# A change to a kernel

A Trainium2 kernel in raw Bass. Each change is traced through the code before it is run; then its result is given, and at the end why.

## The inputs

The reference program's inputs, by name, type and shape:

~~~text
x: float32 [4, 1024, 256]
ctx_1024: float32 [4, 77, 256]
L0_ffn_gate_w: float32 [16, 256]
L0_ffn_gate_b: float32 [16]
L0_ffn_We1: float32 [16, 256, 128]
L0_ffn_be1: float32 [16, 128]
L0_ffn_We2: float32 [16, 128, 256]
L0_ffn_be2: float32 [16, 256]
L0_ffn_We3: float32 [16, 256, 128]
L0_ffn_be3: float32 [16, 128]
L0_ffn_ws1: float32 [256, 256]
L0_ffn_bs1: float32 [256]
L0_ffn_ws2: float32 [256, 256]
L0_ffn_bs2: float32 [256]
L0_ffn_ws3: float32 [256, 256]
L0_ffn_bs3: float32 [256]
~~~

## The kernel

This version passes the check below. Parts that the changes do not touch are left out, as marked.

~~~python
import concourse.bass as bass
from concourse import mybir
ALU = mybir.AluOpType
ACT = mybir.ActivationFunctionType
AX = mybir.AxisListType
F32 = mybir.dt.float32
BF16 = mybir.dt.bfloat16
I32 = mybir.dt.int32
P = 128
QUAD = 32
B, S, D = 4, 1024, 256
CTX = 77
KC = D // P
CH = S // QUAD
LANES = 16
CW = S // LANES
# ... lines 17 to 25 stand in the diff
TILES = B * S // P
TOK = B * S
E = 16
G = 4
I = 128
MS = 2
SLOT_TILES = (2 * TOK + E * (P - 1)) // P
SPARE_TILES = 16
RG = TOK + P
ROW = D + 2
# ... lines 36 to 41 stand in the diff
EPS = 1e-5
ROUND = 1.5 * 2.0 ** 23
GT = 8
LAG = 2
# ... lines 46 to 48 left out
def build(nc, x, ctx, gate_w, gate_b, we1, be1, we2, be2, we3, be3, ws1, bs1, ws2, bs2, ws3, bs3, out):
# ... lines 50 to 53 left out
    def sem(name):
        return nc.alloc_semaphore(name)
    cost_skew = nc.dram_tensor("cost_skew", (2 * P * RUN + 4 * LANES * CH,), F32, kind="Internal").ap()
    mask_skew = nc.dram_tensor("mask_skew", (P, 2, NT + LANES, CH), BF16, kind="Internal").ap()
    slot_rows = nc.dram_tensor("slot_rows", (E * RG + SPARE_TILES * P, ROW), F32, kind="Internal").ap()
    results = nc.dram_tensor("results", (DUMP, D), F32, kind="Internal").ap()
    top = [(nc.sbuf_base + 63) // 64 * 64]
    def size(shape, dt):
        n = 2 if dt is BF16 else 4
        for k in shape[1:]:
            n *= k
        return (n + 31) // 32 * 32
    def place(name, shape, dt=F32, at=None):
        cursor = top if at is None else at
        off = cursor[0]
        cursor[0] = off + size(shape, dt)
        assert cursor[0] <= nc.sbuf_usable_end, (name, cursor[0])
        return nc.alloc_sbuf_tensor_at(name, shape, dt, offset=off)
# ... lines 72 to 85 left out
    xk = place("xk", [P, TILES, XW])
    w13_at = top[0]
    w13 = place("w13", [P, KC, E, WD])
    w2_at = top[0]
    w2 = place("w2", [P, E, WD])
    cost = place("cost", [P, CTX, CH], at=[w2_at])
# ... lines 92 to 96 left out
    gwT = place("gwT", [P, KC, E])
    gb = place("gb", [P, E])
    fill = place("fill", [P, ROW])
    before = place("before", [P, P], BF16)
# ... lines 101 to 108 left out
    landed = place("landed", [P, 8], I32)
    fill_row = place("fill_row", [P, E], I32)
    idx = place("idx", [P, 8], I32)
    low_e = place("low_e", [P, G, G])
# ... lines 113 to 125 stand in the diff
    F = place("F", [P, NT, W])
    v_at = top[0]
    V = place("V", [P, NT + 1, W], BF16)
    A = place("A", [P, NT + 1, W], BF16)
# ... lines 130 to 147 stand in the diff
    bs2b = place("bs2b", [P, D], at=cursor)
    minus = place("minus", [P, P], BF16, at=cursor)
    bs2_part = place("bs2_part", [P, 2, D], BF16, at=cursor)
    meet = place("meet", [P, 2 * CW + 1], at=cursor)
    met = place("met", [P, 2 * CW + 1], at=cursor)
    carry = place("carry", [P, 1], at=cursor)
    cand = place("cand", [P, W], at=cursor)
    hit = place("hit", [P, W], at=cursor)
# ... lines 156 to 161 left out
    past = place("past", [P, W + 1], at=cursor)
    step1 = place("step1", [P, W], at=cursor)
    seed = place("seed", [P, W], at=cursor)
    seeds = place("seeds", [P, W], at=cursor)
    side = place("side", [P, 1], at=cursor)
    side_in = place("side_in", [P, 1], at=cursor)
    assert cursor[0] <= r_at
    zeros = place("zeros", [P, 2 * LANES * CH], at=[m_at])
    ctx_sq = place("ctx_sq", [P, KC, B, CTX], at=[m_at + 4096])
    gw = place("gw", [E, D], at=[m_at + 8192])
    mask = place("mask", [P, 2, NT, CH], BF16, at=[r_at])
# ... lines 173 to 207 left out
    assert cursor[0] <= front_end, (cursor[0], front_end)
# ... lines 209 to 214 left out
    assert cursor[0] <= prev_at
    cursor = [cursor[0]]
    back = [place(f"back{g}", [P, 4, 2, D], at=cursor) for g in range(2)]
    assert cursor[0] <= prev_at
    back += [place("back2", [P, 4, 2, D], at=[low]), place("back3", [P, 4, 2, D], at=[r_at])]
    assert low + size([P, 4, 2, D], F32) <= r_at
# ... lines 221 to 223 left out
    psD = [ps(f"psD{h}", [P, 4, P]) for h in range(2)]
    psC = [ps(f"psC{i}", [P, 512]) for i in range(2)]
    psA = [psC[c][:, 0:B * CTX] for c in range(KC)]
    psM = psD[1][:, :, :].rearrange("p a b -> p (a b)")[:, 0:B * CTX]
# ... lines 228 to 234 stand in the diff
    psB = psC[1][:, 0:D]
    psX = [psD[h][:, 0:2, :].rearrange("p a b -> p (a b)") for h in range(2)]
    psH = [psT[0][h][:, 0:2, :].rearrange("p a b -> p (a b)") for h in range(2)] + [psC[h][:, 0:2 * P] for h in range(2)]
    psY = [psT[1][h][:, 0:2, :].rearrange("p a b -> p (a b)") for h in range(2)]
    psZ = [[psT[1][j][:, :, :].rearrange("p a b -> p (a b)") for j in range(2)], [psC[j][:, :] for j in range(2)]]
# ... lines 240 to 242 left out
    def gather_bank(T):
        return ((psC[0], psC[1], spare)[T % 3] if T < GT else psC[T % 2])[:, 0:XW]
    def turned_bank(g, j):
        bank = psT[g % 2][j][0:KR, :, :].rearrange("p a b -> p (a b)").bitcast(BF16)
# ... lines 247 to 256 left out
    def load_expert(eng, regs, i, c):
        eng.reg_load(regs[c % 8], etab[0:1, bass.ds(8 * i + c, 1)])
# ... lines 259 to 263 left out
    def pipeline(eng, step):
        for c in range(-2, 15):
            step(0, c)
        with eng.Fori(1, LOOPS + 1) as i:
            for c in range(7, 15):
                step(i, c)
        for c in range(8 * LOOPS + 15, SLOT_TILES + 3):
# ... lines 271 to 279 stand in the diff
    const_ready = sem("const_ready")
    pool_step = sem("pool_step")
    dve_step = sem("dve_step")
    var_ready = sem("var_ready")
# ... lines 284 to 291 left out
    ctx_turned = sem("ctx_turned")
    ctxT_ready = sem("ctxT_ready")
# ... lines 294 to 313 left out
    parts_ready = sem("parts_ready")
# ... lines 315 to 339 left out
    mean_step = sem("mean_step")
    x_mean_step = sem("x_mean_step")
# ... lines 342 to 352 left out
    ctx_gate_read = sem("ctx_gate_read")
# ... lines 354 to 380 left out
    split_step = sem("split_step")
# ... lines 382 to 392 left out
        at = PAD + b * (QUAD * RUN - PAD) + CH * lo
        dst = bass.AP(tensor=cost_skew.tensor, offset=at, ap=[[RUN, QUAD], [HALF + 2 * PAD * b, 2], [1, (hi - lo) * CH]])
        return dst
    def raw_in(h, lo, hi):
        n = (hi - lo) * CH
        dst = raw[h:P:2, :, lo:hi, :].rearrange("p s t k -> p s (t k)")
        if h == 0:
            src = bass.AP(tensor=cost_skew.tensor, offset=PAD + lo * CH, ap=[[2 * RUN - CH, P // 2], [RUN, 2], [1, n]])
        else:
            src = bass.AP(tensor=cost_skew.tensor, offset=PAD + HALF + RUN + (lo - LANES + 1) * CH,
                          ap=[[2 * RUN + CH, P // 2], [-RUN, 2], [1, n]])
        return dst, src
    def mask_rows(b, h, lo, hi):
        dst = maskU[QUAD * b:QUAD * b + QUAD, BACK * h + lo:BACK * h + hi, :].rearrange("p i k -> p (i k)")
        n = (hi - lo) * CH
        if h == 0:
            src = bass.AP(tensor=mask_skew.tensor, offset=QUAD * b * 2 * SEG + lo * CH,
                          ap=[[4 * SEG + CH, LANES], [SEG, 2], [1, n]])
        else:
            src = bass.AP(tensor=mask_skew.tensor, offset=(QUAD * b + 1) * 2 * SEG + SEG + (lo + LANES - 1) * CH,
                          ap=[[4 * SEG - CH, LANES], [-SEG, 2], [1, n]])
        return dst, src
    def bands(t, part):
        lo, hi = PARTS[part]
        if hi == NT:
            return bass.AP(tensor=t, offset=lo * CH, ap=[[CTX * CH, P], [0, 1], [1, (CTX - 2 * lo) * CH]])
        return bass.AP(tensor=t, offset=lo * CH, ap=[[CTX * CH, P], [(CTX - hi - lo) * CH, 2], [1, (hi - lo) * CH]])
    with nc.Block() as block:
        @block.sync
        def _(sp):
# ... lines 423 to 432 stand in the diff
                dst = bass.AP(tensor=cost_skew.tensor, offset=b * (QUAD * RUN - PAD),
                              ap=[[RUN, QUAD], [HALF + 2 * PAD * b, 2], [1, PAD]])
                sp.dma_start(dst, zeros[QUAD * b:QUAD * b + QUAD, :].rearrange("p (h n) -> p h n", h=2)
                             ).then_inc(pads_zeroed, 16)
            sp.dma_start(mask_skew[:, :, NT:NT + LANES, :].rearrange("p s t k -> p s (t k)"),
                         zeros[:, 0:PAD].bitcast(BF16).rearrange("p (s n) -> p s n", s=2)).then_inc(pads_zeroed, 16)
            sp.wait_ge(pads_zeroed, 16 * (B + 1))
            for part, (lo, hi) in enumerate(PARTS):
                sp.wait_ge(cost_ready[part], 1)
                for b in range(B):
                    sp.dma_start(ends_out(b, lo, hi),
                                 ends[QUAD * b:QUAD * b + QUAD, :, lo:hi, :].rearrange("p h t k -> p h (t k)")
                                 ).then_inc(cost_out, 16)
                sp.wait_ge(cost_out, 16 * B * (part + 1))
                for h in range(2):
                    sp.dma_start(*raw_in(h, lo, hi)).then_inc(cost_in[part], 16)
# ... lines 449 to 466 left out
            for n in range(SPARE_TILES):
                sp.dma_start(slot_rows[E * RG + n * P:E * RG + (n + 1) * P, :], fill[:, :]).then_inc(spare_filled, 16)
            for part, lo in enumerate(MASK_CUTS):
                hi = NT if part == 0 else MASK_CUTS[part - 1]
                sp.wait_ge(mask_ready, part + 1)
                sp.dma_start(mask_skew[:, :, lo:hi, :].rearrange("p s t k -> p s (t k)"),
                             mask[:, :, lo:hi, :].rearrange("p s t k -> p s (t k)")).then_inc(mask_out, 16)
# ... lines 474 to 481 left out
            for e in range(E):
                sp.reg_load(sp_row[e % 4], fill_row[0:1, e:e + 1])
                at = sp.snap(sp_row[e % 4], min_val=e * RG, max_val=e * RG + TOK)
                sp.dma_start(slot_rows[bass.ds(at, P), :], fill[:, :]).then_inc(filled, 16)
            sp.wait_ge(h_ready, 2 * 4)
            sp.dma_start(b2[:, :, 0:D], be2.partition_broadcast(P)).then_inc(biases_loaded, 16)
            def load_slots(i, u):
                sp.reg_load(sp_row[u % 4], rowtab[0:1, bass.ds(8 * i + u, 1)])
                at = sp.snap(sp_row[u % 4], min_val=0, max_val=E * RG + (SPARE_TILES - 1) * P)
                sp.dma_start(xs[:, u, :], slot_rows[bass.ds(at, P), :]).then_inc(xs_loaded[u], 16)
# ... lines 492 to 520 left out
            for g in range(7):
                sp.wait_ge(combined, g + 1)
                sp.dma_start(out_rows[:, 4 * g:4 * g + 4, :], xk[:, 4 * g:4 * g + 4, 0:D]).then_inc(out_done, 16)
            for j in range(2):
                sp.wait_ge(z_used, 2 * 7 + j + 1)
                sp.dma_start(out_rows[:, 28 + 2 * j:30 + 2 * j, :], xk[:, 28 + 2 * j:30 + 2 * j, 0:D]).then_inc(out_done, 16)
# ... lines 527 to 530 left out
        def _(pool):
# ... lines 532 to 538 left out
            pool.affine_select(out=ident[:, :], in_=ident[:, :], compare_op=ALU.not_equal, fill=1.0, base=0,
                               pattern=[[-1, P]], channel_multiplier=1).then_inc(const_ready, 1)
# ... lines 541 to 545 left out
            pool.affine_select(out=before[:, :], in_=before[:, :], compare_op=ALU.is_gt, fill=0.0, base=0,
                               pattern=[[1, P]], channel_multiplier=-1).then_inc(const_ready, 1)
            pool.affine_select(out=low_e[:, :, :], in_=low_e[:, :, :], compare_op=ALU.is_gt, fill=0.0, base=0,
                               pattern=[[1, G], [-1, G]], channel_multiplier=0).then_inc(const_ready, 1)
            pool.iota(rev_e[:, :], [[-1, E]], base=E, channel_multiplier=0,
                      allow_small_or_imprecise_dtypes=True).then_inc(const_ready, 1)
            pool.iota(lanes[:, :], [[-1, 8]], base=7, channel_multiplier=0,
                      allow_small_or_imprecise_dtypes=True).then_inc(const_ready, 1)
            pool.iota(first_row[:, :], [[RG, E]], base=0, channel_multiplier=0,
                      allow_small_or_imprecise_dtypes=True).then_inc(const_ready, 1)
            for n, (lo, each) in enumerate(((0, TOK // (P // 2)), (P // 2, P // (P // 2)))):
                pool.wait_ge(const_ready, 7 + n)
                pool.iota(base_e[lo:lo + P // 2, :], [[each, E]], base=0, channel_multiplier=0,
                          allow_small_or_imprecise_dtypes=True).then_inc(const_ready, 1)
            pool.wait_ge(const_ready, 9)
            pool.iota(ids[:, :], [[2, TILES]], base=0, channel_multiplier=2 * TILES,
                      allow_small_or_imprecise_dtypes=True).then_inc(const_ready, 1)
            pool.iota(ramp[:, :], [[1, QUAD]], base=0, channel_multiplier=0,
                      allow_small_or_imprecise_dtypes=True).then_inc(ramp_ready, 1)
# ... lines 565 to 597 stand in the diff
            pool.wait_ge(cst_ready, len(PARTS))
            pool.memset(maskU[:, NT:BACK, :], 0.0).then_inc(mask_padded, 1)
            pool.wait_ge(mask_turned, 4)
            pool.iota(tile_no[:, :], [[1, SLOT_TILES]], base=0, channel_multiplier=0,
                      allow_small_or_imprecise_dtypes=True).then_inc(tables_ready, 1)
            pool.wait_ge(tables_ready, 1)
            pool.iota(tile_row[:, :], [[P, SLOT_TILES]], base=0, channel_multiplier=1,
# ... lines 605 to 644 left out
        def _(act):
            act.dma_start(gw[:, :], gate_w).then_inc(weights_loaded, 16)
            act.preload_act_table_set("natural_log_exp_and_others")
            act.wait_ge(ctx_turned, 1)
            for c in range(KC):
                act.activation(ctxT[:, c, :, :].rearrange("p b i -> p (b i)"), psA[c], ACT.Copy,
                               scale=2.0).then_inc(ctxT_ready, 1)
# ... lines 652 to 654 left out
            def copy_turned(n):
# ... lines 656 to 658 left out
                for c in range(KC):
                    ins = act.activation(xT[:, n % 2, c, :, :], psT[n % 2][c][:, :, :], ACT.Copy)
                ins.then_inc(xT_act, 1)
            def inverse_std(h):
# ... lines 663 to 666 left out
                act.activation(sm[:, 1, s], sm[:, 3, s], ACT.Exp, scale=-0.5).then_inc(std_ready, 1)
            def scaled(n):
                act.wait_ge(dist_ready, n + 1)
                act.wait_ge(norm_ready, n // 4 + 1)
                for k in range(4 * n, 4 * n + 4):
                    ins = act.activation(cost[:, :, k], psD[n % 2][:, k % 4, 0:CTX], ACT.Identity,
                                         scale=sm[:, 1, k:k + 1], bias=sm[:, 9, k:k + 1])
                ins.then_inc(dist_act, 1)
            copy_turned(0)
            act.wait_ge(gate_turned, 1)
            act.activation(gwT[:, :, :], psW, ACT.Copy).then_inc(gate_ready, 1)
            copy_turned(1)
            act.wait_ge(aa_spread, 1)
            act.activation(aa_row[:, :], psS, ACT.Copy).then_inc(row_ready, 1)
# ... lines 681 to 688 left out
            for part in range(len(PARTS)):
# ... lines 690 to 696 left out
                act.activation(r, r, ACT.Exp, scale=-0.5).then_inc(inverted, 1)
            def skewed(part):
                lo, hi = PARTS[part]
                act.wait_ge(cost_in[part], 32)
                act.activation(cst[:, lo:hi, 1:W].rearrange("p t (s k) -> p t s k", s=2),
                               raw[:, :, lo:hi, :].rearrange("p s t k -> p t s k"), ACT.Copy).then_inc(cst_ready, 1)
            def turned_rows(n):
                act.wait_ge(nat_turned, n + 1)
                if n >= 2:
                    act.wait_ge(x_gated, n - 1)
# ... lines 707 to 734 stand in the diff
            act.activation(bs2_rows[0:1, :], bs2b[0:1, :], ACT.Copy)
            act.activation(bs2_part[:, 0, :], bs2b[:, :], ACT.Copy).then_inc(bs2_step, 1)
            act.wait_ge(bs2_left, 1)
            act.activation(bs2_rows[QUAD:QUAD + 1, :], psB[QUAD:QUAD + 1, :], ACT.Copy)
            act.activation(bs2_part[:, 1, :], psB, ACT.Copy).then_inc(bs2_step, 1)
            act.wait_ge(bs2_left, 2)
            act.activation(bs2_rows[2 * QUAD:2 * QUAD + 1, :], psB[2 * QUAD:2 * QUAD + 1, :],
                           ACT.Copy).then_inc(bs2_split, 1)
            act.wait_ge(mask_out, 16 * len(MASK_CUTS))
            for b in range(B):
                act.dma_start(*mask_rows(b, 1, *MASK_READS[-1])).then_inc(mask_in_act, 16)
            def mask_turns(g):
                act.wait_ge(mask_turned, g + 1)
                act.activation(maskT[:, GT * g + 4:GT * g + 8, :].rearrange("i t p -> i (t p)"),
                               turned_bank(g, 1), ACT.Copy).then_inc(maskT_act, 1)
            mask_turns(0)
            act.wait_ge(const_ready, CONSTS)
            act.activation(stage[:, :, D:D + 1], ids[:, :].unsqueeze(2), ACT.Copy).then_inc(ids_staged, 1)
            def turned2(n):
                act.wait_ge(x2_turned, n + 1)
                lo = n % 2 * 2 * P
                act.activation(x2T[:, n // 2, :, lo:lo + 2 * P],
                               psD[0][:, :, :].rearrange("p (c u) t -> p c (u t)", c=KC),
                               ACT.Copy).then_inc(x2T_ready, 1)
# ... lines 759 to 770 left out
            def squares(*Ts):
                for T in Ts:
# ... lines 773 to 777 left out
                    act.activation(square[:, T % 2, :], xk[:, T, 0:D], ACT.Square, bias=xk[:, T, XM:XW],
                                   accum_out=sm[:, 2, T:T + 1]).then_inc(squared2, 1)
# ... lines 780 to 783 left out
            for g in range(TILES // GT):
# ... lines 785 to 787 left out
                act.activation(sm[:, 3, s], sm[:, 2, s], ACT.Ln, scale=1.0 / D, bias=eps[:, :]).then_inc(log2_ready, 1)
                act.wait_ge(log2_ready, g + 1)
                act.activation(sm[:, 1, s], sm[:, 3, s], ACT.Exp, scale=-0.5).then_inc(std2_ready, 1)
# ... lines 791 to 814 left out
            def act_step_of(i, c):
                q = 8 * i + c
                if live(i, c + 2):
# ... lines 818 to 821 left out
                    act.activation(w_now[:, (c + 2) % 4, 1, :], w13f[:, bass.ds(E * WD + e, 2 * I)],
                                   ACT.Copy).then_inc(w_act, 1)
                    act.wait_ge(x_turned, q + 3)
                    act.activation(xsT[:, (c + 2) % 4, :, :].rearrange("p c t -> p (c t)"),
                                   psX[c % 2], ACT.Copy).then_inc(xT_copied, 1)
                if live(i, c):
# ... lines 828 to 831 left out
                    act.activation(sg[:, c % 2, :], psH[c % 4][:, 0:P], ACT.Silu,
                                   bias=w13f[:, bass.ds(e + D, 1)]).then_inc(silu_done, 1)
# ... lines 834 to 836 left out
            def scale_rows(g, *ws):
                act.wait_ge(tail_in[g], 16)
                for w in ws:
                    for T in range(4 * g, 4 * g + 4):
                        ins = act.activation(back[g][:, T % 4, w, :], back[g][:, T % 4, w, :], ACT.Copy,
                                             scale=wt[:, w, T:T + 1])
                    ins.then_inc(scaled_rows, 1)
# ... lines 844 to 857 left out
        def _(pe):
            pe.wait_ge(const_ready, 2)
            pe.wait_ge(ctx_loaded, 16)
            for c in range(KC):
                for b in range(B):
                    mm = pe.transpose(psC[c][:, b * CTX:(b + 1) * CTX], ctx_sb[:, b, c * P:(c + 1) * P],
                                      ident[0:CTX, 0:CTX])
            mm.then_inc(ctx_turned, 1)
            pe.wait_ge(weights_loaded, 16)
            for c in range(KC):
                mm = pe.transpose(psW[:, c, :], gw[:, c * P:(c + 1) * P], ident[0:E, 0:E])
            mm.then_inc(gate_turned, 1)
            def centre():
                pe.wait_ge(ctxT_ready, KC)
                for c in range(KC):
                    mm = pe.matmul(psM, mean_w[:, :], ctxT[:, c, :, :].rearrange("p b i -> p (b i)"),
                                   start=(c == 0), stop=(c == KC - 1))
                mm.then_inc(mean_spread, 1)
                pe.wait_ge(squares_ready, KC)
                for b in range(B):
                    for c in range(KC):
                        mm = pe.matmul(psS[QUAD * b:QUAD * b + QUAD, :], ones[:, :], ctx_sq[:, c, b, :],
                                       start=(c == 0), stop=(c == KC - 1))
                mm.then_inc(aa_spread, 1)
# ... lines 882 to 885 left out
            def turn(n):
# ... lines 887 to 890 left out
                for c in range(KC):
                    for k in range(4):
                        mm = pe.transpose(psT[h][c][:, k, :], xk[:, 4 * n + k, c * P:(c + 1) * P], ident[:, :])
                mm.then_inc(turned, 1)
            def distances(n):
                h = n % 2
                pe.wait_ge(xT_act, n + 1)
                if n == 0:
                    pe.wait_ge(ctxT_ready, 2 * KC)
# ... lines 900 to 902 left out
                for k in range(4):
                    for b in range(B):
                        for c in range(KC):
                            mm = pe.matmul(psD[h][QUAD * b:QUAD * b + QUAD, k, 0:CTX],
                                           xT[:, h, c, k, QUAD * b:QUAD * b + QUAD], ctxT[:, c, b, :],
                                           start=(c == 0), stop=(c == KC - 1))
                mm.then_inc(dist_ready, 1)
# ... lines 910 to 914 left out
                    distances(n - 1)
            distances(7)
            pe.wait_ge(gate_ready, 1)
            for c in range(KC):
# ... lines 919 to 931 stand in the diff
                    pe.wait_ge(nat_copied, n - 1)
                for c in range(KC):
                    for k in range(4):
                        mm = pe.transpose(psT[n % 2][c][:, k, :], xk[:, 4 * n + k, c * P:(c + 1) * P], ident[:, :])
                mm.then_inc(nat_turned, 1)
            def gate(n):
                pe.wait_ge(nat_copied, n + 1)
                for k in range(4):
                    for c in range(KC):
                        mm = pe.matmul(psL[:, 4 * n + k, :], xT[:, n % 2, c, k, :], gwT[:, c, :],
                                       start=(c == 0), stop=(c == KC - 1))
                mm.then_inc(x_gated, 1)
            pe.wait_ge(xT_act, 8)
            pe.wait_ge(dist_act, 4)
            pe.wait_ge(dist_dve, 4)
            for n in range(8):
# ... lines 948 to 953 stand in the diff
            pe.wait_ge(minus_ready, 1)
            pe.wait_ge(bs2_step, 1)
            pe.matmul(psB, ident[:, :], bs2b[:, :], start=True, stop=False)
            pe.matmul(psB, minus[:, :], bs2_part[:, 0, :], start=False, stop=True).then_inc(bs2_left, 1)
# ... lines 958 to 963 left out
            pe.wait_ge(mask_ready, len(MASK_CUTS))
            warm_up(16)
            pe.wait_ge(mask_padded, 1)
            pe.wait_ge(mask_in, 16 * (2 * B * (len(MASK_READS) - 1) + B))
            pe.wait_ge(mask_in_act, 16 * B)
            def turn_mask(T):
                dst = turned_bank(T // GT, T % GT // 4)[:, T % 4 * P:(T % 4 + 1) * P]
                pe.transpose(dst[0:BACK, :], maskU[:, 0:BACK, T], identb[:, :])
                mm = pe.transpose(dst[BACK:KR, :], maskU[:, BACK:KR, CH - 1 - T], identb[:, :])
                if T % GT == GT - 1:
                    mm.then_inc(mask_turned, 1)
            for T in range(2 * GT):
                turn_mask(T)
            def gather(T):
# ... lines 978 to 987 left out
                for part in range(3):
                    for b in range(B):
                        mm = pe.matmul(bank[QUAD * b:QUAD * b + QUAD, :], maskT[:, T, QUAD * b:QUAD * b + QUAD],
                                       ctx_parts[:, part, b, :], start=(part == 0), stop=(part == 2))
                mm.then_inc(gathered, 1)
            def turn2(n):
# ... lines 994 to 996 left out
                for u in range(2):
                    for c in range(KC):
                        mm = pe.transpose(psD[0][:, 2 * c + u, :], stage[:, 2 * n + u, c * P:(c + 1) * P], ident[:, :])
                mm.then_inc(x2_turned, 1)
            def ranks(g):
# ... lines 1002 to 1008 left out
                for t in range(GT - 1):
                    later = GT - 1 - t
                    mm = pe.matmul(psR[:, GT * g + t + 1:GT * g + GT, :], onesb[:, :],
                                   ohb[:, GT * g + t, :].unsqueeze(1).to_broadcast([P, later, E]),
                                   start=False, stop=(t == GT - 2))
                mm.then_inc(ranked, 1)
            def shared_h_part(g, m, w):
                if w == 0:
                    if g == 0:
                        pe.wait_ge(maskT_ready, B)
                        pe.wait_ge(maskT_act, B)
# ... lines 1020 to 1024 left out
                for c in range(KC):
                    mm = pe.matmul(psT[m][w][:, :, :].rearrange("p a b -> p (a b)"),
                                   (sw1, sw3)[w][:, c, m * P:(m + 1) * P], x2T[:, g, c, :],
                                   start=(c == 0), stop=(c == KC - 1))
                if w:
                    mm.then_inc(h_ready, 1)
# ... lines 1031 to 1033 left out
            def shared_z_tile(g, j, u):
# ... lines 1035 to 1044 left out
                for m in range(MS):
                    mm = pe.matmul(z, silu[:, silu_half(g), m, (2 * j + u) * P:(2 * j + u + 1) * P], sw2[:, m, :],
                                   start=False, stop=(m == MS - 1))
                if u:
                    mm.then_inc(z_ready, 1)
            def shared_z(g):
# ... lines 1051 to 1057 stand in the diff
            for T in range(GT + 5):
                gather(T)
                if T % GT < 4:
                    first = 2 * GT + T // GT * GT + 2 * (T % GT)
# ... lines 1062 to 1071 left out
            pe.wait_ge(maskT_ready, B)
            pe.wait_ge(maskT_act, B)
# ... lines 1074 to 1105 left out
            def pe_step_of(i, c):
                q = 8 * i + c
                if live(i, c + 2):
# ... lines 1109 to 1112 left out
                    for k in range(KC):
                        mm = pe.transpose(psX[r % 2][:, k * P:(k + 1) * P], xs[:, r % 8, k * P:(k + 1) * P], ident[:, :])
                    mm.then_inc(x_turned, 1)
                if live(i, c):
# ... lines 1117 to 1121 left out
                    for lo in (0, I):
                        for k in range(KC):
                            mm = pe.matmul(psH[c % 4][:, lo:lo + P], w_now[:, c % 4, k, lo:lo + I],
                                           xsT[:, c % 4, k, :], start=(k == 0), stop=(k == KC - 1))
                    mm.then_inc(h_done, 1)
# ... lines 1127 to 1148 left out
        def _(dve):
            done = [0]
            def link(ins):
                done[0] += 1
                ins.then_inc(dve_step, 1)
                dve.wait_ge(dve_step, done[0])
            def start(ins):
                done[0] += 1
                ins.then_inc(dve_step, 1)
# ... lines 1158 to 1169 left out
            def statistics(g):
                dve.wait_ge(x_loaded[g], 16)
                for k in range(8 * g, 8 * g + 8):
                    ins = dve.bn_stats(stats[:, k, :], xk[:, k, 0:D])
# ... lines 1174 to 1187 left out
            def squared(n):
                dve.wait_ge(dist_ready, n + 1)
                dve.wait_ge(norm_ready, n // 4 + 1)
                for k in range(4 * n, 4 * n + 4):
                    ins = dve.tensor_scalar(cost[:, :, k], psD[n % 2][:, k % 4, 0:CTX], sm[:, 1, k:k + 1],
                                            sm[:, 9, k:k + 1], ALU.mult, ALU.add)
                ins.then_inc(dist_dve, 1)
            dve.wait_ge(const_ready, 2)
            dve.tensor_copy(identb[:, :], ident[:, :]).then_inc(parts_ready, 1)
            def pick(one, gap):
# ... lines 1198 to 1209 left out
            for c in range(KC):
                dve.tensor_tensor(ctxT[:, c, :, :].rearrange("p b i -> p (b i)"), psM,
                                  ctxT[:, c, :, :].rearrange("p b i -> p (b i)"), ALU.subtract).then_inc(ctxT_ready, 1)
# ... lines 1213 to 1228 left out
            def clip(part):
                lo, hi = PARTS[part]
# ... lines 1231 to 1235 left out
                ins = dve.tensor_tensor(c, c, row, ALU.add)
                if part == 0:
                    link(ins)
                    ins = dve.tensor_scalar(bands(cost, part), bands(cost, part), 0.0, None, ALU.max)
                ins.then_inc(clipped, 1)
            def refine(part):
                lo, hi = PARTS[part]
                c, r, d, i = (bands(m, part) for m in (cost, root, rest, inv))
                if part == 0:
                    dve.wait_ge(clipped, 1)
                    dve.wait_ge(pads_zeroed, 16 * (B + 1))
# ... lines 1247 to 1251 left out
                for h, (at, one) in enumerate(((lo * CH, 1), ((CTX - lo) * CH - 1, -1))):
                    ins = dve.scalar_tensor_tensor(out=ends[:, h, lo:hi, :].rearrange("p t k -> p (t k)"),
                                                   in0=flat(rest, at, one), scalar=1.5, in1=flat(root, at, one),
                                                   op0=ALU.add, op1=ALU.mult)
                ins.then_inc(cost_ready[part], 1)
# ... lines 1257 to 1263 left out
            dve.tensor_tensor(gwT[:, :, :], gwT[:, :, :], psG.unsqueeze(1).to_broadcast([P, KC, E]),
                              ALU.subtract).then_inc(gate_centred, 1)
# ... lines 1266 to 1272 left out
            def left_wins(t):
                dve.tensor_tensor(M[:, t, 1:W], R[:, t + 1, 0:CW], M[:, t, 1:W], ALU.is_lt)
            onward = [max(q - 2, 0) if q % 2 == 0 else min(q + 2, QUAD - 1) for q in range(QUAD)]
            homeward = [min(q + 2, QUAD - 2) if q % 2 == 0 else max(q - 2, 1) for q in range(QUAD)]
            across = [q ^ 1 for q in range(QUAD)]
            for t in range(NT):
# ... lines 1279 to 1284 stand in the diff
                start(dve.tensor_tensor_scan(R[:, t + 1, :], M[:, t, :], cst[:, t, :], BIG,
                                             ALU.min, ALU.add))
                if t:
                    left_wins(t - 1)
                settle()
                if t + 1 < NT:
                    dve.stream_shuffle(M[:, t + 1, 0:1], R[:, t + 1, CW:W], onward)
                if t == 0:
                    link(dve.memset(R[:, 1, 0:1], BIG))
            def rev(tns, at, n):
# ... lines 1295 to 1297 left out
                return bass.AP(tensor=tns, offset=at, ap=[[row, P], [-1, n]])
            last = R[:, NT, :]
            dve.tensor_copy(meet[:, 0:1], last[:, CW:W])
            start(dve.tensor_tensor(meet[:, 1:W], last[:, 0:CW], last[:, 1:W], ALU.min))
            start(dve.tensor_tensor(meet[:, W:], last[:, 0:CW], last[:, 1:W], ALU.is_le))
            dve.stream_shuffle(carry[:, :], last[:, CW:W], onward)
            left_wins(NT - 1)
            settle()
            link(dve.stream_shuffle(met[:, :], meet[:, :], across))
            start(dve.tensor_tensor(cand[:, 1:W], last[:, 1:W], rev(met, CW, CW), ALU.add))
# ... lines 1308 to 1348 left out
            for t in range(NT - 1, -1, -1):
# ... lines 1350 to 1358 left out
                ins = path(t)
                if t:
                    settle()
                if t in MASK_CUTS:
                    ins.then_inc(mask_ready, 1)
# ... lines 1364 to 1368 left out
            def take(*Ts):
                for T in Ts:
# ... lines 1371 to 1373 left out
                    dve.tensor_tensor(xk[:, T, :], gather_bank(T), xk[:, T, :], ALU.add).then_inc(x2_ready, 1)
# ... lines 1375 to 1394 left out
            def select(g):
                s = slice(GT * g, GT * g + GT)
                po = orig[:, s, :]
                HE = GT * E
# ... lines 1399 to 1404 left out
                hi, lo = (line(a)[:, 0:HE // 2] for a in (t1, t2))
# ... lines 1406 to 1437 left out
            def count(g):
# ... lines 1439 to 1443 left out
                else:
                    ins = dve.tensor_tensor(prevb[:, g + 1, :], t2[:, 0, :], prevb[:, g, :], ALU.add)
                    if g == TILES // GT - 1:
                        ins.then_inc(totals_ready, 1)
# ... lines 1448 to 1466 left out
            dve.wait_ge(x_mean_step, TILES)
# ... lines 1468 to 1470 left out
            for g in range(TILES // GT):
# ... lines 1472 to 1480 left out
                dve.tensor_tensor(sm[:, 4, s], xk[:, s, XM], sm[:, 1, s], ALU.mult).then_inc(norm2_ready, 1)
                settle()
                link(dve.tensor_reduce(r1[:, :], t1[:, :, :], AX.X, ALU.max))
                dve.tensor_tensor(t1[:, :, :], t1[:, :, :], over_e(r1[:, :]), ALU.subtract).then_inc(shifted, 1)
# ... lines 1485 to 1536 left out
            def dve_step_of(i, c):
# ... lines 1538 to 1546 left out
                if live(i, c + 2):
# ... lines 1548 to 1551 left out
                    dve.tensor_copy(w_now[:, (c + 2) % 4, 0, :], w13f[:, bass.ds(e, 2 * I)]).then_inc(w_dve, 1)
                if live(i, c):
# ... lines 1554 to 1557 left out
                    dve.scalar_tensor_tensor(out=idx[:, c % 8:c % 8 + 1], in0=xs[:, c % 8, D + 1:ROW],
                                             scalar=rowf[:, bass.ds(q, 1)], in1=xs[:, c % 8, D:D + 1],
                                             op0=ALU.not_equal, op1=ALU.add).then_inc(id_copied, 1)
# ... lines 1561 to 1569 left out
            whole = (1, 2, 3, 4, 7)
            parts_of = (0, 2, 4, 6, 8, 9, 10, 12)
            def combine(g, w):
                rows = xk[:, 4 * g:4 * g + 4, 0:D]
                if g in whole or (g and w):
                    dve.wait_ge(scaled_rows, parts_of[g] - 1 + w)
                    ins = dve.tensor_tensor(rows, back[g][:, :, w, :], rows, ALU.add)
                else:
                    dve.wait_ge(tail_in[g], 16)
                    for T in range(4 * g, 4 * g + 4):
                        ins = dve.scalar_tensor_tensor(out=xk[:, T, 0:D], in0=back[g][:, T % 4, w, :],
                                                       scalar=wt[:, w, T:T + 1], in1=xk[:, T, 0:D],
                                                       op0=ALU.mult, op1=ALU.add)
                if w and g < 7:
                    ins.then_inc(combined, 1)
# ... lines 1585 to 1635 left out
~~~

## The check

Each version is built for the chip and then run in the instruction-level simulator with its race detector on. The run must end, and the outputs must be finite and agree with the reference within bounds. A version can fail by a data race, a semaphore race, a deadlock, NaN or inf, wrong values, a read of memory that it has not written, or a refusal by the build. The simulator fills memory that was never written with NaN and refuses most reads of bytes that still belong to an earlier tile.

## Change 1, to the kernel above

~~~diff
--- before.py
+++ after.py
@@ -17,9 +17,10 @@
 W = CW + 1
 NT = (CTX + LANES - 1) // 2
 PARTS = ((0, 8), (8, 20), (20, NT))
-MASK_CUTS = (30, 14, 5, 0)
-MASK_READS = ((14, NT), (5, 14), (0, 5))
+MASK_CUTS = (28, 13, 0)
+MASK_READS = ((13, NT), (0, 13))
 BACK = 64
+PICK = 7
 KR = BACK + NT
 RUN = CH * (CTX + 1)
 SEG = CH * (NT + LANES)
@@ -36,6 +37,7 @@
 WD = D + 2
 XW = D + E + 1
 XM = D + E
+PW = 3 * B * XW // PICK
 DUMP = 2 * TOK
 BIG = 1e30
 TINY = 1.2e-38
@@ -113,13 +115,16 @@
     rev_e = place("rev_e", [P, E])
     bs2_rows = place("bs2_rows", [P, D], BF16)
     eps = place("eps", [P, 1])
-    ctx_mean = place("ctx_mean", [KR, B])
+    ctx_mean = place("ctx_mean", [CTX, B])
     low = top[0]
     ends = place("ends", [P, 2, NT, CH])
     r_at = top[0]
     R = place("R", [P, NT + 1, W])
     top[0] = r_at + 13504
     m_at = top[0]
+    split_at = m_at - size([CTX, 3, B, XW], BF16)
+    ctx_split = place("ctx_split", [CTX, 3, B, XW], BF16, at=[split_at])
+    split_row = (split_at - r_at) // (4 * W)
     M = place("M", [P, NT, W])
     cst = place("cst", [P, NT, W])
     f_at = top[0]
@@ -130,18 +135,17 @@
     raw_at = top[0]
     raw = place("raw", [P, 2, NT, CH])
     xT = place("xT", [P, 2, KC, 4, P])
-    ctx_sb_at = top[0]
     ctx_sb = place("ctx_sb", [CTX, B, D])
-    ctx_rest = place("ctx_rest", [KR, B, D], at=[ctx_sb_at])
-    ctx2 = place("ctx2", [KR, B, D])
+    ctx_rest = place("ctx_rest", [CTX, B, D])
     ctxT = place("ctxT", [P, KC, B, CTX])
     top[0] = max(top[0], m_at + 82336)
     front_end = top[0]
     aa_row = place("aa_row", [P, CTX])
     ctx_parts = place("ctx_parts", [KR, 3, B, XW], BF16)
     root = place("root", [P, CTX, CH], at=[v_at])
-    ctxR = place("ctxR", [P, KC, B, NT], at=[v_at + size([P, CTX, CH], F32)])
-    assert v_at + size([P, CTX, CH], F32) + size([P, KC, B, NT], F32) <= raw_at
+    pick_at = v_at + size([P, CTX, CH], F32)
+    pick = place("pick", [CTX, KR], BF16, at=[pick_at])
+    assert pick_at + size([CTX, KR], BF16) <= raw_at
     inv = place("inv", [P, CTX, CH], at=[f_at])
     rest = place("rest", [P, CTX, CH], at=[m_at])
     cursor = [low]
@@ -228,7 +232,7 @@
     psS = psC[0][:, 384:384 + CTX]
     psG = psC[0][:, 464:464 + E]
     psW = psD[0][:, 0, 0:KC * E].rearrange("p (c e) -> p c e", c=KC)
-    psQ = psC[1][0:KR, 0:B * E].rearrange("i (b e) -> i b e", b=B)
+    psQ = psC[1][0:CTX, 0:B * E].rearrange("i (b e) -> i b e", b=B)
     psL = psD[0][:, :, :].rearrange("p a b -> p (a b)").rearrange("p (t e) -> p t e", e=E)
     psR = psD[1][:, :, :].rearrange("p a b -> p (a b)").rearrange("p (t e) -> p t e", e=E)
     psN = psC[0][:, 0:E]
@@ -271,9 +275,10 @@
             step(0, c)
     x_loaded = [sem(f"x_loaded{g}") for g in range(4)]
     ctx_loaded = sem("ctx_loaded")
-    ctx2_loaded = sem("ctx2_loaded")
     ramp_ready = sem("ramp_ready")
-    ctx_reversed = sem("ctx_reversed")
+    ctx_picked = sem("ctx_picked")
+    picks_copied = sem("picks_copied")
+    pick_ready = sem("pick_ready")
     cst_ready = sem("cst_ready")
     mask_padded = sem("mask_padded")
     pads_zeroed = sem("pads_zeroed")
@@ -423,10 +428,6 @@
             sp.dma_start(ctx_sb[:, :, :], ctx.rearrange("b i d -> i b d")).then_inc(ctx_loaded, 16)
             for g in range(4):
                 sp.dma_start(xk[:, 8 * g:8 * g + 8, 0:D], x_rows[:, 8 * g:8 * g + 8, :]).then_inc(x_loaded[g], 16)
-            sp.dma_start(ctx2[0:BACK, :, :], ctx[:, 0:BACK, :].rearrange("b i d -> i b d")).then_inc(ctx2_loaded, 16)
-            for i in range(NT):
-                sp.dma_start(ctx2[BACK + i:BACK + i + 1, :, :],
-                             ctx[:, CTX - 1 - i:CTX - i, :].rearrange("b i d -> i b d")).then_inc(ctx2_loaded, 16)
             sp.wait_ge(zeros_ready, 1)
             sp.wait_ge(x_loaded[3], 16)
             for b in range(B):
@@ -565,33 +566,34 @@
             pool.memset(fill[:, 0:D], 0.0).then_inc(fill_ready, 1)
             pool.iota(fill[:, D:ROW], [[1, 2]], base=DUMP, channel_multiplier=1,
                       allow_small_or_imprecise_dtypes=True).then_inc(fill_ready, 1)
-            pool.wait_ge(ctxT_ready, 2 * KC)
-            flipped = bass.AP(tensor=ctxT, offset=CTX - 1, ap=[[KC * B * CTX, P], [CTX, KC * B], [-1, NT]])
-            pool.tensor_copy(ctxR[:, :, :, :].rearrange("p c b i -> p (c b) i"), flipped).then_inc(ctx_reversed, 1)
-            pool.wait_ge(ctx2_loaded, 16 * (NT + 1))
-            pool.wait_ge(ctx_turned, 1)
-            pool.tensor_copy(ctx_rest[:, :, :], ctx2[:, :, :])
-            pool.tensor_copy(ctx_parts[:, 0, :, 0:D], ctx2[:, :, :]).then_inc(split_step, 1)
+            pool.memset(pick[:, :], 0.0).then_inc(pick_ready, 1)
+            pool.wait_ge(ctx_loaded, 16)
+            pool.tensor_copy(ctx_rest[:, :, :], ctx_sb[:, :, :])
+            pool.tensor_copy(ctx_split[:, 0, :, 0:D], ctx_sb[:, :, :]).then_inc(split_step, 1)
             pool.wait_ge(split_step, 1)
-            pool.tensor_tensor(ctx_rest[:, :, :], ctx_rest[:, :, :], ctx_parts[:, 0, :, 0:D],
+            pool.tensor_tensor(ctx_rest[:, :, :], ctx_rest[:, :, :], ctx_split[:, 0, :, 0:D],
                                ALU.subtract).then_inc(split_step, 1)
             pool.wait_ge(split_step, 2)
-            pool.tensor_copy(ctx_parts[:, 1, :, 0:D], ctx_rest[:, :, :]).then_inc(split_step, 1)
+            pool.tensor_copy(ctx_split[:, 1, :, 0:D], ctx_rest[:, :, :]).then_inc(split_step, 1)
             pool.wait_ge(split_step, 3)
-            pool.tensor_tensor(ctx_rest[:, :, :], ctx_rest[:, :, :], ctx_parts[:, 1, :, 0:D],
+            pool.tensor_tensor(ctx_rest[:, :, :], ctx_rest[:, :, :], ctx_split[:, 1, :, 0:D],
                                ALU.subtract).then_inc(split_step, 1)
             pool.wait_ge(split_step, 4)
-            pool.tensor_copy(ctx_parts[:, 2, :, 0:D], ctx_rest[:, :, :]).then_inc(split_step, 1)
+            pool.tensor_copy(ctx_split[:, 2, :, 0:D], ctx_rest[:, :, :]).then_inc(split_step, 1)
+            pool.wait_ge(pick_ready, 1)
+            for lo, hi, base, step in ((0, BACK, 0, -1), (BACK, KR, 1 - CTX, 1)):
+                pool.affine_select(out=pick[:, lo:hi], in_=pick[:, lo:hi], compare_op=ALU.not_equal, fill=1.0, base=base,
+                                   pattern=[[step, hi - lo]], channel_multiplier=1).then_inc(pick_ready, 1)
             pool.wait_ge(split_step, 5)
             pool.wait_ge(ctx_gate_read, 1)
-            left, whole = ctx_rest[:, :, 0:E + 1], ctx2[:, :, 0:E + 1]
+            left, whole = ctx_rest[:, :, 0:E + 1], ctx_sb[:, :, 0:E + 1]
             pool.tensor_copy(left, whole)
-            pool.tensor_copy(ctx_parts[:, 0, :, D:XW], whole).then_inc(split_step, 1)
+            pool.tensor_copy(ctx_split[:, 0, :, D:XW], whole).then_inc(split_step, 1)
             for part in range(2):
                 pool.wait_ge(split_step, 6 + 2 * part)
-                pool.tensor_tensor(left, left, ctx_parts[:, part, :, D:XW], ALU.subtract).then_inc(split_step, 1)
+                pool.tensor_tensor(left, left, ctx_split[:, part, :, D:XW], ALU.subtract).then_inc(split_step, 1)
                 pool.wait_ge(split_step, 7 + 2 * part)
-                ins = pool.tensor_copy(ctx_parts[:, part + 1, :, D:XW], left)
+                ins = pool.tensor_copy(ctx_split[:, part + 1, :, D:XW], left)
                 if part == 0:
                     ins.then_inc(split_step, 1)
             ins.then_inc(parts_ready, 2)
@@ -707,28 +709,36 @@
                 for c in range(KC):
                     ins = act.activation(xT[:, n % 2, c, :, :], psT[n % 2][c][:, :, :], ACT.Copy)
                 ins.then_inc(nat_copied, 1)
+            def mean_rows(lo, hi):
+                for T in range(lo, hi):
+                    if T >= 2:
+                        act.wait_ge(x_mean_step, T - 1)
+                    act.activation(psC[0][:, T % 2 * D:T % 2 * D + D], xk[:, T, 0:D], ACT.Copy, scale=-1.0 / D,
+                                   accum_out=xk[:, T, XM:XW]).then_inc(x_mean_step, 1)
             skewed(0)
             act.wait_ge(ctx_gated, 1)
             act.wait_ge(split_step, 5)
             for b in range(B):
-                act.activation(ctx_rest[:, b, :], ctx2[:, b, :], ACT.Copy, scale=-1.0 / D,
+                act.activation(ctx_rest[:, b, :], ctx_sb[:, b, :], ACT.Copy, scale=-1.0 / D,
                                accum_out=ctx_mean[:, b:b + 1]).then_inc(mean_step, 1)
+            act.wait_ge(mean_step, B)
+            act.activation(ctx_sb[:, :, E:E + 1], ctx_mean[:, :].unsqueeze(2), ACT.Copy)
+            act.activation(ctx_sb[:, :, 0:E], psQ, ACT.Copy, scale=-0.5).then_inc(ctx_gate_read, 1)
+            turned_rows(0)
             skewed(1)
-            act.wait_ge(mean_step, B)
-            act.activation(ctx2[:, :, E:E + 1], ctx_mean[:, :].unsqueeze(2), ACT.Copy)
-            act.activation(ctx2[:, :, 0:E], psQ, ACT.Copy, scale=-0.5).then_inc(ctx_gate_read, 1)
-            turned_rows(0)
             turned_rows(1)
+            turned_rows(2)
             skewed(2)
-            for n in range(2, 8):
+            for n in range(PICK):
+                act.wait_ge(ctx_picked, n + 1)
+                act.activation(ctx_parts[:, :, :, :].rearrange("r s b d -> r (s b d)")[:, PW * n:PW * n + PW],
+                               psC[n % 2][0:KR, 0:PW], ACT.Copy).then_inc(picks_copied, 1)
+            for n in range(3, 8):
                 turned_rows(n)
+                mean_rows(6 * (n - 3), 6 * (n - 2))
             act.wait_ge(x_gated, 8)
             act.activation(xk[:, :, D:XM], psL, ACT.Copy).then_inc(x_gate_ready, 1)
-            for T in range(TILES):
-                if T >= 2:
-                    act.wait_ge(x_mean_step, T - 1)
-                act.activation(psC[0][:, T % 2 * D:T % 2 * D + D], xk[:, T, 0:D], ACT.Copy, scale=-1.0 / D,
-                               accum_out=xk[:, T, XM:XW]).then_inc(x_mean_step, 1)
+            mean_rows(30, TILES)
             act.wait_ge(bs2_loaded, 16)
             act.wait_ge(bs2_zeroed, 1)
             act.activation(minus[:, :], ident[:, :], ACT.Copy, scale=-1.0).then_inc(minus_ready, 1)
@@ -919,13 +929,9 @@
                 mm = pe.matmul(psG, mean_w[:, :], gwT[:, c, :], start=(c == 0), stop=(c == KC - 1))
             mm.then_inc(gate_mean, 1)
             pe.wait_ge(gate_centred, 1)
-            pe.wait_ge(ctx_reversed, 1)
             for b in range(B):
                 for c in range(KC):
-                    pe.matmul(psQ[0:BACK, b, :], ctxT[:, c, b, 0:BACK], gwT[:, c, :], start=(c == 0), stop=(c == KC - 1))
-                for c in range(KC):
-                    mm = pe.matmul(psQ[BACK:KR, b, :], ctxR[:, c, b, :], gwT[:, c, :],
-                                   start=(c == 0), stop=(c == KC - 1))
+                    mm = pe.matmul(psQ[:, b, :], ctxT[:, c, b, :], gwT[:, c, :], start=(c == 0), stop=(c == KC - 1))
             mm.then_inc(ctx_gated, 1)
             def turn_nat(n):
                 if n >= 2:
@@ -948,6 +954,15 @@
                 turn_nat(n)
                 if n:
                     gate(n - 1)
+                if n == 2:
+                    pe.wait_ge(parts_ready, 3)
+                    pe.wait_ge(pick_ready, 3)
+                    for k in range(PICK):
+                        if k >= 2:
+                            pe.wait_ge(picks_copied, k - 1)
+                        pe.matmul(psC[k % 2][0:KR, 0:PW], pick[:, :],
+                                  ctx_split[:, :, :, :].rearrange("i s b d -> i (s b d)")[:, PW * k:PW * k + PW],
+                                  start=True, stop=True).then_inc(ctx_picked, 1)
             gate(7)
             pe.wait_ge(ctx_gate_read, 1)
             pe.wait_ge(bs2_loaded, 16)
@@ -1051,7 +1066,7 @@
                 for j in range(2):
                     for u in range(2):
                         shared_z_tile(g, j, u)
-            pe.wait_ge(parts_ready, 3)
+            pe.wait_ge(picks_copied, PICK)
             pe.wait_ge(shared_small, 96)
             pe.wait_ge(bs2_split, 1)
             pe.wait_ge(x_mean_step, TILES)
@@ -1279,6 +1294,8 @@
                 for part, (lo, _) in enumerate(PARTS):
                     if t == lo:
                         dve.wait_ge(cst_ready, part + 1)
+                if t + 2 == split_row:
+                    dve.wait_ge(ctx_picked, PICK)
                 start(dve.tensor_tensor(M[:, t, 1:W], R[:, t, 0:CW], R[:, t, 1:W], ALU.min))
                 dve.tensor_tensor(F[:, t, 1:W], R[:, t, 0:CW], R[:, t, 1:W], ALU.is_le)
                 settle()
~~~

### Trace

1. The diff, in order.
- Constants: `MASK_CUTS` goes from four to three entries, `MASK_READS` from three to two; `PICK`, `PW` are new.
- Layout: `ctx_mean` has 77 rows; `ctx_split` lies below `m_at`, over the end of `R`; `ctx_rest` gets its own bytes; `ctx2`, `ctxR` go; `pick` comes after `root`.
- `psQ` has 77 rows.
- Semaphores: two removed, three added.
- SP: 47 ctx2 DMAs removed.
- Pool: splits `ctx_sb` into `ctx_split` and builds `pick`.
- ACT: means, pick copies, and `mean_rows` interleaved with `turned_rows`.
- PE: one psQ group per b; seven pick matmuls at n == 2; a new wait before gather.
- DVE: a wait inside the scan loop.

2. Sizes. NT = 46, KR = 110, XW = 273. 3·4·273 = 3276 = 7·468, so `PW` = 468 divides exactly. 468 fp32 are 1872 bytes, inside a 2 KiB bank. Matmul k takes columns 468k to 468k+467, and the last ends at 3275.

3. Does `ctx_split` collide with anything? It takes 6552 bytes, padded to 6560. `m_at` = `r_at` + 13504, so it starts at `r_at` + 6944 and ends exactly at `m_at`, below `zeros` and `rest`. `R` rows are 260 bytes, and `split_row` = 6944 // 260 = 26. Row 26 covers 6760 to 7019 and is the first to touch it. Row t+1 is written at trip t: t = 24 writes row 25 (6500 to 6759), t = 25 writes row 26. The wait `t + 2 == split_row` fires at t = 24, one trip early. The count `PICK` is the completion of all seven reading matmuls. The scratch chain starting at `low` is bounded by `assert cursor[0] <= r_at`. `mask` and `back3` at `r_at` belong to the traceback and the combine.

4. `pick`. `root` is 77·32·4 = 9856 bytes, so `pick` occupies `v_at` + 9856 to +10080. V is 6112 bytes and A the next 6112, so it lies in A rows 28 to 30. Could A be written while PE still reads `pick`? The printed scan loop writes only R, M and F. A writer of A after that loop follows the ctx_picked wait. Lines 1266 to 1272 are left out. The old `ctxR` used the same start but was written later; an early tenant of those bytes would have to be in left-out lines, and none is printed.

5. Space. Formerly `ctx_sb`/`ctx_rest` shared 4096 bytes and `ctx2` took 4096; now `ctx_sb` and `ctx_rest` take 4096 each. Nothing after them moves.

6. Are the pick values right? First select: p − j == 0 gives 1 at p = j for j = 0..63. Second: 1 − 77 + p + j == 0 gives p = 76 − j for j = 0..45, the old `CTX - 1 - i`. `pick_ready` reaches 1 after the memset, which Pool awaits, and 3 after both selects, which PE awaits. Each output row sums one bf16 value and zeros, so the fp32 result copied to bf16 is exact. Both operands are bf16 in SBUF on 77 partitions; the output has 110 partitions in PSUM. The name `pick` is also a function in the DVE body, but that binding is local there; PE and Pool see the tensor.

7. The Pool split. `ctx_loaded` 16 precedes the reads. Dropping `ctx_turned` matters only if Pool overwrites PE's input; `ctx_rest` is no longer over `ctx_sb`. The chain 1 to 5 is on `split_step`, with a wait before each dependent operation. ACT awaits 5 before dumping into `ctx_rest`. ACT then overwrites `ctx_sb[:, :, 0:E+1]`: PE's transposes finished, because ACT waited for `ctx_turned`; Pool's reads finished at 5; ACT's own mean reads at `mean_step` B. Pool resumes after `ctx_gate_read`, and its last copy adds 2 to `parts_ready`, giving 3 with `identb`.

8. psQ. `psQ[:, b, :]` uses 128 by 77 weights, one closed group after another on the same bank. The formerly reversed half now comes through `pick`, since psQ values enter `ctx_sb`, then `ctx_split`. Scale −0.5 is unchanged.

9. The pick matmuls and PSUM. k = 0 writes psC[0]: earlier readers are the activations that read `psA[0]` and `aa_row` on ACT, earlier in its in-order queue than the `ctx_gate_read` increment, and psG on DVE, closed by `gate_centred`. k = 1 writes psC[1], where psQ was read before `ctx_gate_read`, which reaches PE through `parts_ready` 3. k = 2 waits `picks_copied` 1, k = 6 waits 5: copy k−2 is done in each case.

10. Is there a cycle? PE at n = 2 has needed nat_copied 2, given by `turned_rows(0)` and `(1)`. ACT's `turned_rows(2)` needs nat_turned 3 and x_gated 1, both issued before the picks. `skewed(2)` needs cost_in[2], fed by DVE work before the scan. Pool's share needs only `ctx_gate_read`, raised before `turned_rows(0)`. ACT then copies; PE reaches 7; DVE at t = 24 proceeds. `skewed(2)` also supplies t = 20 with no dependence on the picks. No cycle appears.

11. `mean_rows`. n = 3..7 gives tiles 0–5, 6–11, 12–17, 18–23, 24–29, then 30–31: 32 in all. T waits for T−1, so the same half two tiles back is complete. It writes psC[0]; does PE touch that bank then? ACT's copy n = 6 waited for ctx_picked 7, the last pick. PE then runs `turn_nat` on psT and `gate` on psD[0]; psB is psC[1], after `minus_ready`. ACT's write over psC[0] after its own read of copy 6 is write-after-read in a strict FIFO queue, as the Trainium skill describes ScalarE, with `turned_rows(3)` in between. Columns XM differ from the 0:D that PE reads and D:XM written later. The body of `warm_up` is left out; its printed call follows the waits on bs2 steps.

12. Gather. `picks_copied` 7 covers every write of `ctx_parts`. `identb` for `turn_mask` is covered by the earlier `parts_ready` 3.

13. Masks. `t in MASK_CUTS` fires at 28, 13, 0, three increments for three stores. Stores are 28–45, 13–27, 0–12. Read (13, 46) touches t from 13 to 60, written plus zero pad; read (0, 13) touches 0 to 27. PE's total is 16·(8+4) = 192 by formula. SP lines 474 to 481 are left out, so their match to this cannot be read; ACT's share uses `MASK_READS[-1]` after all stores.

14. Weighing. No fault is found in the printed lines. The riskiest access is DVE's overwrite of `ctx_split` by R row 26, closed by `dve.wait_ge(ctx_picked, PICK)` at t = 24. What remains is unseen tenants of the `pick` and upper `R` bytes, which could show as a race or a refused read. The forecast is that the version passes.

Verdict before the run: it passes the check (chance of passing: 83 in 100).

### Result

The version failed with a data race.

~~~text
RaceCondition: Single-core race (core 0)
WRITE(psC0) without proper synchronization with prior op READ(psC0) which is Activation instruction #73, but this WRITE is only synchronized with Activation instructions through #71.
Prior Instruction I-1367 : ACT Activation wait:S[ctx_picked]>=7 out=[dt.bfloat16@ctx_parts_106_set+2808:[[3276, 110], [1, 468]]] in=[dt.float32@psC0_set:[[512, 110], [1, 468]], 0, 1, 0] func=ActivationFunctionType.Copy  update:S[picks_copied]++1
Current Instruction I-1372 : ACT Activation out=[dt.float32@psC0_set:[[512, 128], [1, 256]], dt.float32@xk_63_set+272:[[8736, 128], [1, 1]]] in=[dt.float32@xk_63_set:[[8736, 128], [1, 256]], 0, -0.00390625, 0] func=ActivationFunctionType.Copy  update:S[x_mean_step]++1
~~~

## Trying a fix

The message sets ACT instruction I-1372, a write of psC0 columns 0 to 255 with `x_mean_step`, against ACT's own earlier read I-1367, #73: pick copy 6 of columns 0 to 467. ACT is synchronised only through #71, copy 4: copy 6 waits `ctx_picked` 7, and matmul 6 had waited `picks_copied` 5. `mean_rows` waits on nothing for T = 0 and T = 1, and T = 1 overlaps the same read in columns 256 to 467. The change set this off by placing `mean_rows(0, 6)` after the copies. Step 11 saw this pair but relied on queue order. A repair must order both writes after copy 6's completion. One wait for `picks_copied` at `PICK` before the loop does so; no other printed place shows the same slip.

~~~diff
--- before.py
+++ after.py
@@ -734,4 +734,5 @@
                 act.activation(ctx_parts[:, :, :, :].rearrange("r s b d -> r (s b d)")[:, PW * n:PW * n + PW],
                                psC[n % 2][0:KR, 0:PW], ACT.Copy).then_inc(picks_copied, 1)
+            act.wait_ge(picks_copied, PICK)
             for n in range(3, 8):
                 turned_rows(n)
~~~

The seven copies alone raise `picks_copied`, and all are issued before the new wait, so it must be met and adds no cycle. It covers both halves of psC0, and later tiles wait for the tile two back. No bytes or counts change. What remains is a second fault that the race hid: the left-out SP lines for the mask reads, or an unseen tenant of the bytes of `pick` or `ctx_split`. These look less likely than a pass. Chance of passing: 84 in 100.

The patched version passed the check.

The run confirms the cause and the wait: the race is gone, and neither doubt in the forecast led to a failure in the check. The patched version was not run on a chip. The patch cures the fault. Placed before the loop, the wait also holds back `turned_rows(3)`, which does not write psC0. Just before `mean_rows(0, 6)` would be the narrower place, not tried.

## Why change 1 failed

The rule, of which the checker's message shows a case: a compute instruction that overwrites what an earlier compute instruction of the same engine, here ACT, reads needs a wait or an explicit drain that proves the earlier read complete; queue order alone does not count. Before the change there were no pick copies, and ACT's mean writes into psC[0] came after `act.wait_ge(x_gated, 8)`. Harm on a chip is not run and not settled: the Trainium skill calls ScalarE a strict FIFO but says back-to-back ACTIVATEs overlap. The stale values that it measured were in read-after-write cases; this pair is a write after a read.

The trace in hindsight. Step 11 took issue order for completion order and assumed that the checker grants it. The printed code argues otherwise: `mean_rows` itself has `act.wait_ge(x_mean_step, T - 1)` to separate two ACT writes of the same half, which would be needless if queue order were enough. Following the semaphores backwards from T = 0 would have stopped two copies short of the last.

Step 9 closes `aa_row` by a different argument, and it holds: PE waits on a chain from the completion of a later ACT instruction, the one that raises `ctx_gate_read`. The kernel relies on the same when `ins.then_inc(nat_copied, 1)` stands for both copies. Step 11 names no completion wait before the writes of T = 0 and T = 1 that reaches copy 6 or anything after it.

Step 14 then named the `ctx_split` overwrite as riskiest, which the wait at t = 24 does order; the patched version passed with it unchanged. The sizes and counts recomputed in steps 2, 3, 4, 10 and 13 hold.

To carry over. When an engine's compute instruction overwrites bytes that its own earlier compute instruction reads, trace a semaphore chain to the write from the completion of that read, or of a later compute instruction of the same in-order engine, or find an explicit drain of that engine between the two. A PE round trip that proves only the copy two before complete, or FIFO issue alone, does not satisfy this checker.
